# A change to a kernel

A Trainium2 kernel in raw Bass. Each change is traced through the code before it is run; then its result is given, and at the end why.

## The inputs

From the reference program:

~~~python
kernel_name = 'mk_xattn_ffn_d4_seqx_r8_9b6396'
~~~

The reference program's inputs, by name, type and shape:

~~~text
x: float32 [16, 128, 256]
ctx_512: float32 [16, 128, 64]
L0_xattn_Wc: float32 [256, 256]
L0_xattn_bc: float32 [256]
L0_ffn_router_w: float32 [2048, 256]
L0_ffn_router_b: float32 [2048]
L0_ffn_expert_w: float32 [8, 256, 256]
L0_ffn_expert_b: float32 [8, 256]
L1_xattn_Wq: float32 [2048, 256]
L1_xattn_w_kc_q: float32 [16, 128, 192]
L1_xattn_w_kc_kv: float32 [16, 128, 64]
L1_xattn_W_qr: float32 [16, 192, 64]
L1_xattn_W_kr: float32 [16, 64, 64]
L1_xattn_Wo: float32 [256, 2048]
L1_ffn_w_gate: float32 [704, 256]
L1_ffn_w_up: float32 [704, 256]
L1_ffn_w_down: float32 [256, 704]
L1_ffn_up_reorder_index: int32 [256]
L1_ffn_down_reorder_index: int32 [704]
L2_xattn_Wq: float32 [2048, 256]
L2_xattn_w_kc_q: float32 [16, 128, 192]
L2_xattn_w_kc_kv: float32 [16, 128, 64]
L2_xattn_W_qr: float32 [16, 192, 64]
L2_xattn_W_kr: float32 [16, 64, 64]
L2_xattn_Wo: float32 [256, 2048]
L2_ffn_gate_w: float32 [16, 256]
L2_ffn_u: float32 [1024, 256]
L2_ffn_g: float32 [1024, 256]
L2_ffn_d: float32 [256, 1024]
L3_xattn_Wq: float32 [256, 256]
L3_xattn_Wkv_expand: float32 [512, 64]
L3_xattn_Wout: float32 [256, 256]
L3_ffn_gate_w: float32 [256, 16]
L3_ffn_expert_bias: float32 [16]
L3_ffn_shared_gate_w: float32 [256, 128]
L3_ffn_shared_up_w: float32 [256, 128]
L3_ffn_shared_down_w: float32 [128, 256]
L3_ffn_experts_gate_up: float32 [16, 256, 256]
L3_ffn_experts_down: float32 [16, 128, 256]
~~~

## The kernel

This version passes the check below. Parts that the changes do not touch are left out, as marked.

~~~python
from contextlib import ExitStack
import numpy as np
import concourse.bass as bass
from concourse import mybir
F32 = mybir.dt.float32
BF16 = mybir.dt.bfloat16
I32 = mybir.dt.int32
ALU = mybir.AluOpType
ACT = mybir.ActivationFunctionType
AX = mybir.AxisListType
P = 128
TILES = 16
D = 256
KC = D // P
H = 16
# ... lines 16 to 22 left out
FF1 = 704
# ... lines 24 to 26 left out
FP8_MAX = 448.0
# ... lines 28 to 54 left out
        return np.repeat(np.sin(f), 2, axis=-1), np.repeat(np.cos(f), 2, axis=-1)
# ... lines 56 to 66 left out
class Steps:
    def __init__(self, eng, sem, per=0):
        self.eng, self.sem, self.per, self.i, self.k, self.base = eng, sem, per, 0, 0, 0
    def tile(self, i):
        self.i, self.k = i, 0
    def __call__(self, ins):
        self.k += 1
        ins.then_inc(self.sem, 1)
        self.eng.wait_ge(self.sem, self.i * self.per + (self.k + self.base))
    def go(self, ins):
        self.k += 1
        ins.then_inc(self.sem, 1)
        return self.k
    def need(self, k):
        self.eng.wait_ge(self.sem, self.i * self.per + (k + self.base))
    def end(self):
# ... lines 83 to 88 stand in the diff
    return ap.rearrange("p (k a) -> p k a", a=1).to_broadcast([ap.shape[0], ap.shape[1], n])
def build(nc, ins, out, stop=99):
    ctx = ExitStack()
    with ctx:
# ... lines 93 to 95 left out
        def sems(prefix, names):
            made = {n: scope[-1].enter_context(nc.semaphore(prefix + "_" + n)) for n in names.split()}
            owned.extend(made.values())
            return made
        cat, cn = const_layout()
        X = sb("X", [P, TILES, D])
# ... lines 102 to 105 left out
        xn = sb("xn", [P, D])
        xnT = sb("xnT", [P, KC, P])
# ... lines 108 to 113 left out
        vcur = sb("vcur", [P, H * 17])
        st6 = sb("st6", [P, 6])
        mv = sb("mv", [P, 2])
        vr = sb("vr", [P, 1])
        mhalf = sb("mhalf", [P, 1])
        rstd = sb("rstd", [P, 1])
        warm = sb("warm", [P, 1])
# ... lines 121 to 124 left out
        ps = ctx.enter_context(nc.psum_tensor("ps", [P, 8, 512], F32))
# ... lines 126 to 128 left out
        ident, ones, pair = const("ident"), const("ones"), const("pair")
        G = sems("g", "consts x ctx out half wl kv kvt kvs b w bs b3 one3")
        class Arena:
            def __init__(self, at=0):
                self.at = at
            def take(self, n, rows=P):
                a = arena[0:rows, self.at:self.at + n]
                self.at += n
                assert self.at <= ARN, self.at
                return a
        LN_STEPS = 1
        def norm_dve(dve, st, S, i):
            xt = row(X, i)
            dve.bn_stats(st6[:, :], xt).then_inc(S["bn"], 1)
            dve.wait_ge(S["bn"], i + 1)
            dve.sem_inc(S["seen"], 1)
            dve.bn_aggr(mv[:, :], st6[:, :]).then_inc(S["mv"], 1)
# ... lines 146 to 151 stand in the diff
            pool.tensor_tensor(rstd[:, :], vr[:, :], mhalf[:, :], ALU.pow).then_inc(S["rstd"], 1)
        def norm_pe(pe, S, i):
            pe.wait_ge(S["xn"], i + 1)
            for c in range(KC):
                t = pe.transpose(ps[:, 4, c * P:(c + 1) * P], xn[:, c * P:(c + 1) * P], ident)
            t.then_inc(S["xT"], 1)
        def norm_act(act, S, i):
            act.wait_ge(S["xT"], i + 1)
            act.activation(xnT[:, :, :], ps[:, 4, 0:KC * P].rearrange("p (c s) -> p c s", c=KC), ACT.Copy).then_inc(S["xnT"], 1)
        TAIL = "mx sub exp prT prTs pv rden cN cT cTs o xo"
        def softmax_dve(dve, S, i):
            for b in range(4):
                sc = ps[:, b, :].rearrange("p (k t) -> p k t", k=4)
                dve.wait_ge(S["sc"], 4 * i + (b + 1))
# ... lines 166 to 184 left out
            dve.tensor_tensor(row(X, i), ps[:, 7, 0:D], row(X, i), ALU.add).then_inc(S["xo"], 1)
# ... lines 186 to 196 left out
        def weigh_pe(pe, S, i, w, v_of):
# ... lines 198 to 203 left out
            for b in range(4):
                if b < 3:
                    turn(b + 1)
                pe.wait_ge(S["prTs"], 4 * i + (b + 1))
# ... lines 208 to 214 stand in the diff
            for q in range(n // g):
                pe.wait_ge(S["cN"], 4 * i + (4 if n == 2 else 2 * q + 2))
                for k in range(g):
                    c = q * g + k
                    t = pe.transpose(ps[:, 5 + q, k * P:(k + 1) * P], cN[:, c * P:(c + 1) * P], ident)
                t.then_inc(S["cT"], 1)
            for q in range(n // g):
                pe.wait_ge(S["cTs"], (n // g) * i + (q + 1))
# ... lines 223 to 242 stand in the diff
                front(i + 2)
            step(LAST - 1)
            divide_dve(dve, S, LAST, w, cN_of)
            add_out_dve(dve, S, LAST)
            dve.wait_ge(S["xo"], TILES)
        def gpsimd_order(pool, S, front, dst, src):
            def values(i):
# ... lines 250 to 263 stand in the diff
                prT_act(act, S, i, 1)
                exp_act(act, S, i, scale, 3)
                prT_act(act, S, i, 2)
                prT_act(act, S, i, 3)
            def step(i):
# ... lines 269 to 278 stand in the diff
                front(i + 2)
# ... lines 280 to 292 stand in the diff
            scores(LAST)
            project(LAST - 1, True)
            weigh(LAST)
            project(LAST, False)
        NORM = "bn seen mv var rstd xn xT xnT sc dve"
        with nc.Block() as block:
# ... lines 299 to 302 left out
            def _(sp):
                sp.dma_start(C[:, :], ins["consts"]).then_inc(G["consts"], 16)
                sp.dma_start(CTX[:, :, :], ins["ctx"]).then_inc(G["ctx"], 16)
                sp.dma_start(X[:, :, :], ins["x"]).then_inc(G["x"], 16)
# ... lines 307 to 341 left out
        A = Arena(AFTER_A0)
# ... lines 343 to 358 left out
        def split_bias(pool):
            st = Steps(pool, G["bs"])
            pool.memset(ones3, 1.0).then_inc(G["one3"], 1)
            pool.wait_ge(G["b"], 32)
            for k in range(3):
                st(pool.tensor_copy(parts[:, k, :, :], b16))
# ... lines 365 to 374 stand in the diff
            with nc.Block() as block:
                @block.sync
                def _(sp):
                    sp.dma_start(rep, ins["ctx_rep"]).then_inc(S["w"], 16)
                    sp.dma_start(wc, ins["w0c"]).then_inc(S["w"], 16)
                    sp.dma_start(bc, ins["b0c"]).then_inc(S["w"], 16)
                    load_f0(sp)
                @block.gpsimd
                def _(pool):
                    v4 = va.rearrange("p t (g n) -> p t g n", g=4)
                    pool.wait_ge(G["ctx"], 16)
                    pool.memset(v4[:, :, :, 16:17], 1.0).then_inc(S["pl"], 1)
                    for g in range(4):
# ... lines 388 to 408 stand in the diff
                    def scores(i):
                        pe.wait_ge(S["xnT"], i + 1)
                        pe.wait_ge(S["kd"], 2 * i + 2)
                        for j in range(4):
                            r = slice(32 * j, 32 * j + 32)
                            if not first(i):
                                pe.wait_ge(S["cN"], 4 * i + (j - 3))
                            for c in range(2):
                                t = pe.matmul(ps[:, j, c * 256:(c + 1) * 256], xnT[r, c, :],
                                              kcur[r, c * 256:(c + 1) * 256], start=True, stop=True)
                            t.then_inc(S["sc"], 1)
                    def weigh(i):
# ... lines 421 to 428 stand in the diff
            def experts(n):
                return A.take(n * D).rearrange("p (e o) -> p e o", e=n)
            xTs = [xnT[:, :, :], A.take(KC * P).rearrange("p (c s) -> p c s", c=KC)]
# ... lines 432 to 440 left out
            def bc(ap, n):
                return ap.rearrange("p (a o) -> p a o", a=1).to_broadcast([P, n, D])
            def steps(eng, body):
                body(0, 0)
                body(1, 1)
                with eng.Fori(0, (TILES - 4) // 2) as k:
                    for u in range(2):
# ... lines 448 to 455 stand in the diff
                    def body(i, u):
                        if not last(i, 2):
                            norm_pool(pool, S, i + 2)
                        pool.wait_ge(S["m1"], i + 1)
                        if not (type(i) is int and i < 2):
                            pool.wait_ge(S["ce"], E0 * i - E0)
                        pool.sem_inc(S["pl"], 1)
                        pool.tensor_tensor(EX[u], L[u], bc(hi1, E0), ALU.subtract).then_inc(S["sub"], 1)
                        pool.wait_ge(S["ex"], i + 1)
                        pool.sem_inc(S["pl"], 1)
                        pool.tensor_tensor(df, df, ones[:, 0:1].to_broadcast([P, D]), ALU.add).then_inc(S["ex1"], 1)
                        pool.wait_ge(S["mask"], i + 1)
                        pool.wait_ge(S["exps"], i + 1)
                        pool.sem_inc(S["pl"], 1)
# ... lines 470 to 474 left out
                def _(pe):
# ... lines 476 to 493 left out
                    def logits(i, u):
                        pe.wait_ge(S["xnT"], i + 1)
                        def free(q):
# ... lines 497 to 499 left out
                    def outputs(i, u):
                        def free(q):
# ... lines 502 to 523 left out
                            act.sem_inc(S["seen"], 1)
# ... lines 525 to 551 left out
                        dve.sem_inc(S["seen"], 1)
                        dve.bn_aggr(mv[:, :], st6[:, :]).then_inc(S["mv"], 1)
                        dve.wait_ge(S["mv"], i + 1)
                        dve.tensor_scalar(vr[:, :], mv[:, 1:2], EPS, None, ALU.add).then_inc(S["var"], 1)
# ... lines 556 to 559 left out
                        dve.tensor_scalar(xn[:, :], row(X, i), mv[:, 0:1], rstd[:, 0:1], ALU.subtract, ALU.mult).then_inc(S["xn"], 1)
# ... lines 561 to 615 left out
        def latent_attn(layer):
# ... lines 617 to 695 left out
            with nc.Block() as block:
# ... lines 697 to 703 stand in the diff
                            for g in range(G8):
                                pool.wait_ge(S["qp"], G8 * i + (g + 1))
                                if g >= 2:
                                    pool.wait_ge(S["r"], G8 * i + (g - 1))
                                for f in range(2):
                                    t = pool.tensor_tensor(qr2[:, g % 2, f, :, :], qc[:, g % 2, f, :, :], qs[:, g % 2, 1 - f, :, :], ALU.add)
                                t.then_inc(S["qs"], 1)
                    gpsimd_order(pool, S, front, vcur[:, 0:DC + 1], KVA)
                @block.vector
                def _(dve):
                    cN_v = cN[:, :].rearrange("p (a k v d) -> p a k v d", a=2, k=4, v=2)
# ... lines 715 to 721 stand in the diff
                                dve.wait_ge(S["ql"], G8 * i + (g + 1))
                                if g >= 2:
                                    dve.wait_ge(S["qs"], G8 * i + (g - 1))
                                for f in range(2):
                                    dve.tensor_tensor(qc[:, g % 2, f, :, :], q[:, f, :, :], tab("cosq", f), ALU.mult)
                                    t = dve.tensor_tensor(qs[:, g % 2, f, :, :], q[:, f, :, :], tab("sinq", f), ALU.mult)
                                t.then_inc(S["qp"], 1)
                        else:
                            dve.wait_ge(S["r"], 2 * i + 2)
                            dve.tensor_copy(rT[:, 4:8, :], ps[:, 6, :].rearrange("p (m s) -> p m s", m=4)).then_inc(S["rTs"], 1)
                    attn_vector(dve, S, front, lambda i: None, DC + 1, lambda b: cN_v[:, b // 2, :, b % 2, :])
# ... lines 733 to 739 stand in the diff
                    attn_scalar(act, S, front, 1.0, 8)
                @block.tensor
                def _(pe):
# ... lines 743 to 751 left out
                    def rotated(i, g):
                        pe.wait_ge(S["qs"], G8 * i + (g + 1))
                        for k in range(2):
                            for f in range(2):
                                t = pe.matmul(ps[DC * k:DC * k + DC, 6 + g // 4, (g % 4) * P:(g % 4 + 1) * P], dm[:, f, 2 * g + k, :],
# ... lines 757 to 763 stand in the diff
                            for g in range(1, G8):
                                queries(i, g)
                                rotated(i, g - 1)
                            rotated(i, G8 - 1)
                        else:
                            for q in range(2):
                                for k in range(4):
                                    for c in range(KC):
                                        m = 4 * q + k
                                        t = pe.matmul(ps[:, 5 + q, k * P:(k + 1) * P], af[:, c * 1024 + m * P:c * 1024 + (m + 1) * P], xnT[:, c, :],
                                                      start=(c == 0), stop=(c == KC - 1))
                                t.then_inc(S["r"], 1)
                    def scores(i):
                        pe.wait_ge(S["rTs"], 2 * i + 2)
                        pe.wait_ge(S["kc"], i + 1)
                        for a in range(2):
                            if not first(i):
                                pe.wait_ge(S["cN"], 4 * i + (2 * a - 2))
                            for k in range(4):
                                for v in range(2):
                                    r = slice(DC * v, DC * v + DC)
                                    t = pe.matmul(ps[:, 2 * a + v, k * P:(k + 1) * P], rT[r, 4 * a + k, :], kcur[r, 0:P], start=True, stop=True)
                                    if k == 3:
                                        t.then_inc(S["sc"], 1)
# ... lines 788 to 794 stand in the diff
            A = Arena()
            idx = A.take(FC1).bitcast(I32)
            nat = {n: A.take(FC1 * D).rearrange("p (c n) -> p c n", c=FC1) for n in "gu"}
            nat["d"] = A.take(KC * FF1).rearrange("p (c n) -> p c n", c=KC)
            V = A.take(FC1 * D)
            M = A.take(FC1 * D)
            Q = A.take(FC1 * D // 2).bitcast(BF16)
            qT = {n: A.take(KC * FF1 // 2).bitcast(BF16).rearrange("p (c n) -> p c n", c=KC) for n in "gu"}
            qT["d"] = A.take(FC1 * D // 2).bitcast(BF16).rearrange("p (c n) -> p c n", c=FC1)
            ws = {"g": A.take(FF1), "u": A.take(FF1), "d": A.take(D)}
            dg = A.take(FC1 * P)
# ... lines 806 to 809 left out
            xqT = A.take(KC * P // 2).bitcast(BF16).rearrange("p (c s) -> p c s", c=KC)
            sm = A.take(8)
            psb = ps[:, :, :].rearrange("p b n -> p (b n)").bitcast(BF16)
            def quantise(dve, st, dst, v, m):
                st(dve.tensor_scalar(m.bitcast(I32), v.bitcast(I32), 0x7F800000, None, ALU.bitwise_and))
                st(dve.tensor_scalar(m, m, 2.0 ** -6, 1.5 * 2.0 ** 20, ALU.max, ALU.mult))
                st(dve.tensor_tensor(v, v, m, ALU.add))
                return dve.tensor_tensor(dst, v, m, ALU.subtract)
            with nc.Block() as block:
# ... lines 819 to 877 left out
                def _(act):
                    for k, n in enumerate("dgu"):
# ... lines 880 to 882 left out
                        act.activation(ws[n], flat[:, 0:w], ACT.Copy).then_inc(S["bcs"], 1)
                        act.wait_ge(S["qT"], k + 1)
                        if n == "d":
                            act.activation(qT["d"][:, 0:FC1 - 1, :], psb[:, 0:(FC1 - 1) * D].rearrange("p (c n) -> p c n", n=D), ACT.Copy)
                            act.activation(qT["d"][0:FL1, FC1 - 1, :], psb[0:FL1, (FC1 - 1) * D:FC1 * D], ACT.Copy).then_inc(S["qTs"], 1)
                        else:
                            act.activation(qT[n], psb[:, 0:2048].rearrange("p (c n) -> p c n", c=2)[:, :, 0:FF1], ACT.Copy).then_inc(S["qTs"], 1)
                    act.wait_ge(S["qTs"], 3)
            with nc.Block() as block:
                @block.gpsimd
                def _(pool):
                    with pool.Fori(0, TILES) as i:
                        norm_pool(pool, S, i)
                @block.vector
                def _(dve):
                    st = Steps(dve, S["dve2"], 17)
                    xq = Q[:, 0:D]
                    tq = Q[:, D:D + FF1]
                    G_, U_ = GU[:, 0:FF1], GU[:, FF1:2 * FF1]
                    with dve.Fori(0, TILES) as i:
                        st.tile(i)
                        norm_dve(dve, st, S, i)
                        dve.wait_ge(S["xn"], i + 1)
                        st(dve.tensor_reduce(sm[:, 0:1], xn[:, :], AX.X, ALU.max, apply_absolute_value=True))
                        st(dve.tensor_scalar(sm[:, 0:1], sm[:, 0:1], 1.0 / FP8_MAX, None, ALU.mult))
                        st(dve.reciprocal(sm[:, 1:2], sm[:, 0:1]))
                        st(dve.tensor_scalar(V[:, 0:D], xn[:, :], sm[:, 1:2], None, ALU.mult))
                        quantise(dve, st, xq, V[:, 0:D], M[:, 0:D]).then_inc(S["xq"], 1)
                        dve.wait_ge(S["gu"], i + 1)
                        dve.scalar_tensor_tensor(G_, ps[:, 0:2, :].rearrange("p b n -> p (b n)")[:, 0:FF1], sm[:, 0:1], ws["g"], ALU.mult, ALU.mult).then_inc(S["sgu"], 1)
                        st(dve.scalar_tensor_tensor(U_, ps[:, 2:4, :].rearrange("p b n -> p (b n)")[:, 0:FF1], sm[:, 0:1], ws["u"], ALU.mult, ALU.mult))
                        dve.wait_ge(S["sil"], i + 1)
                        st(dve.tensor_tensor(U_, G_, U_, ALU.mult))
                        st(dve.tensor_reduce(sm[:, 2:3], U_, AX.X, ALU.max, apply_absolute_value=True))
                        st(dve.tensor_scalar(sm[:, 2:3], sm[:, 2:3], 1.0 / FP8_MAX, None, ALU.mult))
                        st(dve.reciprocal(sm[:, 3:4], sm[:, 2:3]))
                        st(dve.tensor_scalar(V[:, 0:FF1], U_, sm[:, 3:4], None, ALU.mult))
                        quantise(dve, st, tq, V[:, 0:FF1], M[:, 0:FF1]).then_inc(S["tq"], 1)
                        dve.wait_ge(S["o"], i + 1)
                        st(dve.scalar_tensor_tensor(V[:, 0:D], ps[:, 7, 0:D], sm[:, 2:3], ws["d"], ALU.mult, ALU.mult))
                        dve.tensor_tensor(row(X, i), row(X, i), V[:, 0:D], ALU.add).then_inc(S["xo"], 1)
                        dve.wait_ge(S["xo"], i + 1)
                        st.end()
                @block.tensor
                def _(pe):
                    with pe.Fori(0, TILES) as i:
                        pe.wait_ge(S["xq"], i + 1)
                        for c in range(KC):
                            t = pe.transpose(psb[:, 4096 + c * P:4096 + (c + 1) * P], Q[:, c * P:(c + 1) * P], idb)
                        t.then_inc(S["xqT"], 1)
                        pe.wait_ge(S["xqTs"], i + 1)
                        for q, n in enumerate("gu"):
                            for a, b in ((0, 512), (512, FF1)):
                                for c in range(KC):
                                    t = pe.matmul(ps[:, 2 * q + a // 512, 0:b - a], xqT[:, c, :], qT[n][:, c, a:b], start=(c == 0), stop=(c == KC - 1))
                        t.then_inc(S["gu"], 1)
                        pe.wait_ge(S["tq"], i + 1)
                        for c in range(FC1):
                            h = P if c < FC1 - 1 else FL1
                            t = pe.transpose(psb[0:h, 5120 + c * P:5120 + (c + 1) * P], Q[:, D + c * P:D + c * P + h], idb)
                        t.then_inc(S["tT"], 1)
                        pe.wait_ge(S["tTs"], 2 * i + 2)
                        for c in range(FC1):
                            h = P if c < FC1 - 1 else FL1
                            t = pe.matmul(ps[:, 7, 0:D], tqT[0:h, c, :], qT["d"][0:h, c, :], start=(c == 0), stop=(c == FC1 - 1))
                        t.then_inc(S["o"], 1)
                @block.scalar
                def _(act):
                    act.activation(warm[:, :], warm[:, :], ACT.Silu).then_inc(S["warm"], 1)
                    with act.Fori(0, TILES) as i:
                        act.wait_ge(S["xqT"], i + 1)
                        act.activation(xqT, psb[:, 4096:4096 + KC * P].rearrange("p (c s) -> p c s", c=KC), ACT.Copy).then_inc(S["xqTs"], 1)
                        act.wait_ge(S["sgu"], i + 1)
                        act.activation(GU[:, 0:FF1], GU[:, 0:FF1], ACT.Silu).then_inc(S["sil"], 1)
                        act.wait_ge(S["tT"], i + 1)
                        act.activation(tqT[:, 0:FC1 - 1, :], psb[:, 5120:5120 + (FC1 - 1) * P].rearrange("p (c s) -> p c s", s=P), ACT.Copy).then_inc(S["tTs"], 1)
                        act.activation(tqT[0:FL1, FC1 - 1, :], psb[0:FL1, 5120 + (FC1 - 1) * P:5120 + FC1 * P], ACT.Copy).then_inc(S["tTs"], 1)
        GT = 4
        GN = GT * P
        def route(layer, S, XT, LG, gw):
            with nc.Block() as block:
                @block.gpsimd
                def _(pool):
                    with pool.Fori(0, TILES) as i:
                        norm_pool(pool, S, i)
                @block.vector
                def _(dve):
                    with dve.Fori(0, TILES) as i:
                        norm_dve(dve, None, S, i)
                        dve.wait_ge(S["lg"], i + 1)
                        dve.tensor_copy(row(LG, i), ps[:, 5, 0:E2]).then_inc(S["lgs"], 1)
# ... lines 974 to 989 left out
        def top_two(dve, st, Z, s1, s2, w, m1, m2, top):
            first = const("first").rearrange("p (a e) -> p a e", a=1).to_broadcast([P, TILES, E2])
# ... lines 992 to 1001 left out
        def layer2_ffn():
# ... lines 1003 to 1008 left out
            V, m, eq, gt = (A.take(P) for _ in range(4))
            T, cand, add = (A.take(1).bitcast(I32) for _ in range(3))
# ... lines 1011 to 1099 left out
            with nc.Block() as block:
# ... lines 1101 to 1131 left out
                def _(dve):
                    st = Steps(dve, S["q"], 8)
                    with dve.Fori(0, TILES // GT) as i:
                        st.tile(i)
                        for b in range(8):
                            z = 3 * (b % 2)
                            dve.wait_ge(S["sil"], 8 * i + (b + 1))
# ... lines 1139 to 1142 left out
                        for k in range(GT):
                            dve.wait_ge(S["o"], GT * i + (k + 1))
                            xk = X[:, bass.ds(i * GT + k, 1), :].rearrange("p a n -> p (a n)")
                            dve.tensor_tensor(xk, ps[:, 6 + k % 2, 0:D], xk, ALU.add).then_inc(S["xo"], 1)
# ... lines 1147 to 1153 stand in the diff
            ct = A.take(TILES * P, DC).rearrange("p (t s) -> p t s", t=TILES)
            idb = A.take(P // 2).bitcast(BF16)
            cab = A.take(P).bitcast(BF16).rearrange("p (k t) -> p k t", k=2)
            qT = A.take(KC * P).rearrange("p (c s) -> p c s", c=KC)
            kd = kcur[:, :].rearrange("p (c v s) -> p c v s", c=2, v=2)
            ccur = rT[0:DC, 0, :]
            v17 = vcur[:, :].rearrange("p (h n) -> p h n", h=H)
            with nc.Block() as block:
# ... lines 1162 to 1166 left out
                def _(pool):
                    pool.memset(v17[:, :, 16:17], 1.0).then_inc(S["on"], 1)
# ... lines 1169 to 1174 stand in the diff
                        front(i + 1)
                @block.vector
                def _(dve):
                    dve.tensor_copy(idb, ident).then_inc(S["on"], 1)
                    dve.tensor_copy(cab, const("causal").rearrange("p (a t) -> p a t", a=1).to_broadcast([P, 2, P])).then_inc(S["on"], 1)
                    cN_v = cN[:, 0:D].rearrange("p (c j v d) -> p c j v d", c=2, j=4, v=2)
                    dve.wait_ge(S["on"], 3)
# ... lines 1182 to 1192 stand in the diff
                            act.activation(kd[:, :, v, :], ps[:, 5, KC * P:2 * KC * P].rearrange("p (c s) -> p c s", c=KC), ACT.Copy,
                                           scale=pair[:, v:v + 1]).then_inc(S["kd"], 1)
                    attn_scalar(act, S, front, 0.25, 2)
                @block.tensor
                def _(pe):
# ... lines 1198 to 1204 stand in the diff
                        pe.matmul(ps[:, 6, 0:D], ccur, wv, start=True, stop=True).then_inc(S["v"], 1)
                        pe.wait_ge(S["xnT"], i + 1)
                        for m in range(2):
                            for c in range(KC):
                                pe.matmul(ps[:, 5, m * P:(m + 1) * P], wq[:, c * D + m * P:c * D + (m + 1) * P], xnT[:, c, :], start=(c == 0), stop=(c == KC - 1))
                        for m in range(2):
                            t = pe.matmul(ps[:, 5, (2 + m) * P:(3 + m) * P], wk[:, m * P:(m + 1) * P], ccur, start=True, stop=True)
                        t.then_inc(S["qk"], 1)
                    def scores(i):
                        pe.wait_ge(S["qks"], i + 1)
                        pe.wait_ge(S["kd"], 2 * i + 2)
                        for j in range(4):
# ... lines 1217 to 1219 left out
                            for c in range(2):
                                o = ps[:, j, c * 256:(c + 1) * 256]
                                pe.matmul(o, qT[r, c, :], kcur[r, c * 256:(c + 1) * 256], start=True, stop=False)
                                t = pe.matmul(o, idb, cab, start=False, stop=True)
                            t.then_inc(S["sc"], 1)
# ... lines 1225 to 1231 stand in the diff
            A = Arena()
            gw = A.take(KC * E2)
# ... lines 1234 to 1237 left out
            gu = A.take(KC * E2 * 2 * FF3).rearrange("p (c e n) -> p c e n", c=KC, e=E2)
            dn = A.take(E2 * D).rearrange("p (e n) -> p e n", e=E2)
            sgu = A.take(KC * 2 * FF3).rearrange("p (c n) -> p c n", c=KC)
# ... lines 1241 to 1279 left out
                    def down(i, e):
                        pe.wait_ge(S["h"], NE * i + (e + 1))
                        if e >= 2:
                            pe.wait_ge(S["xo"], NE * i + (e - 1))
                        wt = dn[:, e, :] if e < E2 else sdn
                        for k in range(GT):
                            t = pe.matmul(ps[:, 4 + 2 * (e % 2) + k // 2, (k % 2) * D:(k % 2 + 1) * D], HT[:, e % 2, k * P:(k + 1) * P], wt, start=True, stop=True)
                        t.then_inc(S["o"], 1)
# ... lines 1288 to 1348 left out
        with nc.Block() as block:
            @block.sync
            def _(sp):
                sp.dma_start(out, X[:, :, :]).then_inc(G["out"], 16)
                sp.wait_ge(G["out"], 16)
STOP = 8
def kernel(**inputs):
    import concourse.bacc as _bacc
    from concourse.bass_utils import run_bass_kernel_spmd as _run
    g = {k: np.asarray(v) for k, v in inputs.items()}
# ... lines 1359 to 1361 left out
    a = {"x": g["x"].transpose(1, 0, 2), "consts": const_values(), "ctx": g["ctx_512"].transpose(1, 0, 2)}
# ... lines 1363 to 1369 stand in the diff
    a["b0e"] = g["L0_ffn_expert_b"].reshape(1, -1)
# ... lines 1371 to 1399 left out
~~~

## The check

Each version is built for the chip and then run in the instruction-level simulator with its race detector on. The run must end, and the outputs must be finite and agree with the reference within bounds. A version can fail by a data race, a semaphore race, a deadlock, NaN or inf, wrong values, a read of memory that it has not written, or a refusal by the build. The simulator fills memory that was never written with NaN and refuses most reads of bytes that still belong to an earlier tile.

## Change 1, to the kernel above

~~~diff
--- before.py
+++ after.py
@@ -83,6 +83,8 @@
         assert self.k == self.per, (self.k, self.per)
 def first(i):
     return type(i) is int and i == 0
+def last(i, ahead):
+    return type(i) is int and i + ahead >= TILES
 def row(t, i):
     return t[:, bass.ds(i, 1), :].rearrange("p a n -> p (a n)")
 def cols(ap, n):
@@ -146,6 +148,8 @@
             dve.wait_ge(S["mv"], i + 1)
             dve.tensor_scalar(vr[:, :], mv[:, 1:2], EPS, None, ALU.add).then_inc(S["var"], 1)
             dve.wait_ge(S["rstd"], i + 1)
+            if not first(i):
+                dve.wait_ge(S["xT"], i)
             dve.tensor_scalar(xn[:, :], xt, mv[:, 0:1], rstd[:, 0:1], ALU.subtract, ALU.mult).then_inc(S["xn"], 1)
         def norm_pool(pool, S, i):
             pool.wait_ge(S["var"], i + 1)
@@ -208,7 +212,7 @@
                 for k in range(4):
                     t = pe.matmul(ps[:, b, k * w:(k + 1) * w], prT[:, 4 * b + k, :], v_of(b, k), start=True, stop=True)
                 t.then_inc(S["pv"], 1)
-        def project_pe(pe, S, i, n, wout, free=None, bias=None):
+        def project_pe(pe, S, i, n, wout, free=None):
             g = min(n, 4)
             if free is not None:
                 free()
@@ -223,20 +227,22 @@
                 for k in range(g):
                     c = q * g + k
                     t = pe.matmul(ps[:, 7, 0:D], cT[:, c * P:(c + 1) * P], wout[:, c * D:(c + 1) * D],
-                                  start=(c == 0), stop=(c == n - 1 and bias is None))
-            if bias is not None:
-                t = pe.matmul(ps[:, 7, 0:D], ones[0:1, :], bias, start=False, stop=True)
+                                  start=(c == 0), stop=(c == n - 1))
             t.then_inc(S["o"], 1)
         LAST = TILES - 1
         def attn_vector(dve, S, front, after, w, cN_of):
             def step(i):
+                if not last(i, 2):
+                    norm_dve(dve, None, S, i + 2)
                 divide_dve(dve, S, i, w, cN_of)
                 after(i + 1)
                 softmax_dve(dve, S, i + 1)
                 add_out_dve(dve, S, i)
+            norm_dve(dve, None, S, 0)
             front(0)
             after(0)
             softmax_dve(dve, S, 0)
+            norm_dve(dve, None, S, 1)
             front(1)
             with dve.Fori(0, LAST - 1) as i:
                 step(i)
@@ -250,14 +256,17 @@
                 pool.wait_ge(S["pv"], 4 * i)
                 pool.sem_inc(S["seen2"], 1)
                 pool.tensor_copy(dst, row(src, i)).then_inc(S["vc"], 1)
+            norm_pool(pool, S, 0)
             front(0)
             pool.tensor_copy(dst, src[:, 0, :]).then_inc(S["vc"], 1)
+            norm_pool(pool, S, 1)
             front(1)
             with pool.Fori(0, LAST - 1) as i:
+                norm_pool(pool, S, i + 2)
                 values(i + 1)
                 front(i + 2)
             values(LAST)
-        def attn_scalar(act, S, front, scale, n):
+        def attn_scalar(act, S, front, scale, n, keys=lambda i: None):
             def weigh(i):
                 prT_act(act, S, i, 0)
                 exp_act(act, S, i, scale, 2)
@@ -269,10 +278,18 @@
                 weigh(i)
                 exp_act(act, S, i + 1, scale, 0)
                 exp_act(act, S, i + 1, scale, 1)
+                if not last(i, 2):
+                    norm_act(act, S, i + 2)
                 cT_act(act, S, i, n)
+                if not last(i, 2):
+                    keys(i + 2)
+            norm_act(act, S, 0)
+            keys(0)
             front(0)
             exp_act(act, S, 0, scale, 0)
             exp_act(act, S, 0, scale, 1)
+            norm_act(act, S, 1)
+            keys(1)
             front(1)
             with act.Fori(0, LAST - 1) as i:
                 step(i)
@@ -280,13 +297,16 @@
             step(LAST - 1)
             weigh(LAST)
             cT_act(act, S, LAST, n)
-        def attn_tensor(pe, front, scores, weigh, project):
+        def attn_tensor(pe, S, front, scores, weigh, project):
+            norm_pe(pe, S, 0)
             front(0)
             scores(0)
+            norm_pe(pe, S, 1)
             front(1)
             with pe.Fori(0, LAST - 1) as i:
                 weigh(i)
                 scores(i + 1)
+                norm_pe(pe, S, i + 2)
                 project(i, True)
                 front(i + 2)
             weigh(LAST - 1)
@@ -365,10 +385,10 @@
                 st(pool.tensor_tensor(b16, b16, parts[:, k, :, :], ALU.subtract))
             pool.wait_ge(G["one3"], 1)
         def layer0_attn():
-            S = sems("a0", NORM + " " + TAIL + " w kd pl vc seen2")
+            S = sems("a0", NORM + " " + TAIL + " w kd pl vc seen2 xb")
             A = Arena()
             wc = A.take(KC * D)
-            bc = A.take(D, 1)
+            bc = A.take(D)
             rep = A.take(KC * TILES * P).rearrange("p (c t s) -> p c t s", c=KC, t=TILES)
             va = A.take(TILES * 68).rearrange("p (t n) -> p t n", t=TILES)
             kd = kcur[:, :].rearrange("p (c v s) -> p c v s", c=2, v=2)
@@ -388,21 +408,25 @@
                         pool.tensor_copy(v4[:, :, g, 0:16], CTX[:, :, 16 * g:16 * g + 16]).then_inc(S["pl"], 1)
                     pool.wait_ge(S["pl"], 5)
                     split_bias(pool)
-                    gpsimd_order(pool, S, lambda i: norm_pool(pool, S, i), vcur[:, 0:68], va)
+                    pool.wait_ge(S["w"], 48)
+                    def front(i):
+                        pool.wait_ge(S["xn"], i + 1)
+                        pool.sem_inc(S["seen2"], 1)
+                        pool.tensor_tensor(row(X, i), row(X, i), bc, ALU.add).then_inc(S["xb"], 1)
+                    gpsimd_order(pool, S, front, vcur[:, 0:68], va)
                 @block.vector
                 def _(dve):
                     dve.wait_ge(G["x"], 16)
                     cN_v = cN[:, 0:D].rearrange("p (c j v d) -> p c j v d", c=2, j=4, v=2)
-                    attn_vector(dve, S, lambda i: norm_dve(dve, None, S, i), lambda i: None, 17, lambda b: cN_v[:, :, b, :, :])
+                    attn_vector(dve, S, lambda i: None, lambda i: dve.wait_ge(S["xb"], i + 1), 17, lambda b: cN_v[:, :, b, :, :])
                 @block.scalar
                 def _(act):
                     act.wait_ge(S["w"], 48)
-                    def front(i):
-                        norm_act(act, S, i)
+                    def keys(i):
                         src = rep[:, :, bass.ds(i, 1), :].rearrange("p c a s -> p c (a s)")
                         for v in range(2):
                             act.activation(kd[:, :, v, :], src, ACT.Copy, scale=pair[:, v:v + 1]).then_inc(S["kd"], 1)
-                    attn_scalar(act, S, front, 0.25, 2)
+                    attn_scalar(act, S, lambda i: None, 0.25, 2, keys)
                 @block.tensor
                 def _(pe):
                     pe.wait_ge(S["w"], 48)
@@ -421,8 +445,7 @@
                         pe.wait_ge(S["vc"], i + 1)
                         weigh_pe(pe, S, i, 17,
                                  lambda j, k: vcur[:, 17 * ((8 * (k // 2) + 2 * j) // 4):17 * ((8 * (k // 2) + 2 * j) // 4) + 17])
-                    attn_tensor(pe, lambda i: norm_pe(pe, S, i), scores, weigh,
-                                lambda i, free: project_pe(pe, S, i, 2, wc, None, bc))
+                    attn_tensor(pe, S, lambda i: None, scores, weigh, lambda i, free: project_pe(pe, S, i, 2, wc))
         def layer0_ffn():
             S = sems("f0", "bn seen mv var rstd xn xT xnT lg lgs net m1 d ex sub exps me mask ex1 wt fin ce eo xo pl")
             A = Arena(AFTER_F0)
@@ -448,8 +471,6 @@
                         body(2 * k + (2 + u), u)
                 body(TILES - 2, 0)
                 body(TILES - 1, 1)
-            def last(i, ahead):
-                return type(i) is int and i + ahead >= TILES
             with nc.Block() as block:
                 @block.gpsimd
                 def _(pool):
@@ -697,7 +718,8 @@
                 @block.gpsimd
                 def _(pool):
                     def front(i):
-                        norm_pool(pool, S, i)
+                        if not first(i):
+                            pool.wait_ge(S["sc"], 4 * i)
                         pool.sem_inc(S["seen2"], 1)
                         pool.tensor_copy(kcur[:, 0:P], row(KVT, i)).then_inc(S["kc"], 1)
                         if rot:
@@ -715,7 +737,6 @@
                     def tab(name, f):
                         return const(name, HQ)[:, f * P:(f + 1) * P].rearrange("p (a s) -> p a s", a=1).to_broadcast([HQ, 2, P])
                     def front(i):
-                        norm_dve(dve, None, S, i)
                         if rot:
                             for g in range(G8):
                                 q = ps[0:HQ, 4 + g % 2, :].rearrange("p (f k s) -> p f k s", f=2, k=2)
@@ -733,7 +754,6 @@
                 @block.scalar
                 def _(act):
                     def front(i):
-                        norm_act(act, S, i)
                         for q in range(2 if rot else 1):
                             act.wait_ge(S["r"], G8 * i + (4 * q + 4) if rot else 2 * i + 1)
                             act.activation(rT[:, 4 * q:4 * q + 4, :], ps[:, (6 if rot else 5) + q, :].rearrange("p (m s) -> p m s", m=4), ACT.Copy).then_inc(S["rTs"], 1)
@@ -757,7 +777,6 @@
                                               qr2[:, g % 2, f, k, :], start=(f == 0), stop=(f == 1))
                         t.then_inc(S["r"], 1)
                     def front(i):
-                        norm_pe(pe, S, i)
                         pe.wait_ge(S["xnT"], i + 1)
                         if rot:
                             queries(i, 0)
@@ -788,7 +807,7 @@
                     def weigh(i):
                         pe.wait_ge(S["vc"], i + 1)
                         weigh_pe(pe, S, i, DC + 1, lambda b, k: vcur[:, 0:DC + 1])
-                    attn_tensor(pe, front, scores, weigh,
+                    attn_tensor(pe, S, front, scores, weigh,
                                 lambda i, free: project_pe(pe, S, i, 8, bf, (lambda: pe.wait_ge(S["rTs"], 2 * i + 4)) if free else None))
         def layer1_ffn():
             S = sems("f1", NORM + " warm dve2 idx wd ga pq qT qTs dg bc bcs ax xq xqT xqTs gu sgu sil ts tq tT tTs o xo")
@@ -1147,7 +1166,7 @@
                         dve.wait_ge(S["xo"], GT * i + GT)
                         st.end()
         def layer3_attn():
-            S = sems("a3", "seen bn mv var rstd xn xT xnT sc dve " + TAIL + " w kd cc qk qks v vs on")
+            S = sems("a3", "seen bn mv var rstd xn xT xnT sc dve " + TAIL + " w kd cc qk qks v vs on seen2")
             A = Arena()
             wq, wo = A.take(KC * D), A.take(KC * D)
             wk, wv = A.take(D, DC), A.take(D, DC)
@@ -1169,6 +1188,9 @@
                     pool.wait_ge(S["w"], 80)
                     def front(i):
                         norm_pool(pool, S, i)
+                        if not first(i):
+                            pool.wait_ge(S["qk"], i)
+                            pool.sem_inc(S["seen2"], 1)
                         pool.tensor_copy(ccur, row(ct, i)).then_inc(S["cc"], 1)
                     front(0)
                     with pool.Fori(0, TILES - 1) as i:
@@ -1182,11 +1204,10 @@
                     def after(i):
                         dve.wait_ge(S["v"], i + 1)
                         dve.tensor_copy(v17[:, :, 0:16], ps[:, 6, 0:D].rearrange("p (h n) -> p h n", h=H)).then_inc(S["vs"], 1)
-                    attn_vector(dve, S, lambda i: norm_dve(dve, None, S, i), after, 17, lambda b: cN_v[:, :, b, :, :])
+                    attn_vector(dve, S, lambda i: None, after, 17, lambda b: cN_v[:, :, b, :, :])
                 @block.scalar
                 def _(act):
                     def front(i):
-                        norm_act(act, S, i)
                         act.wait_ge(S["qk"], i + 1)
                         act.activation(qT, ps[:, 5, 0:KC * P].rearrange("p (c s) -> p c s", c=KC), ACT.Copy).then_inc(S["qks"], 1)
                         for v in range(2):
@@ -1198,7 +1219,6 @@
                     pe.wait_ge(S["w"], 80)
                     pe.wait_ge(S["on"], 3)
                     def front(i):
-                        norm_pe(pe, S, i)
                         pe.wait_ge(S["cc"], i + 1)
                         if not first(i):
                             pe.wait_ge(S["vs"], i)
@@ -1225,7 +1245,7 @@
                     def weigh(i):
                         pe.wait_ge(S["vs"], i + 1)
                         weigh_pe(pe, S, i, 17, lambda j, k: v17[:, 8 * (k // 2) + 2 * j + k % 2, :])
-                    attn_tensor(pe, front, scores, weigh,
+                    attn_tensor(pe, S, front, scores, weigh,
                                 lambda i, free: project_pe(pe, S, i, 2, wo, (lambda: pe.wait_ge(S["kd"], 2 * i + 4)) if free else None))
         def layer3_ffn():
             S = sems("f3", "seen bn mv var rstd xn xT xnT dve w xt lg lgs ex g u sil h o xo warm")
@@ -1363,7 +1383,7 @@
     ct = g["ctx_512"].transpose(2, 0, 1)
     a["ctx_rep"] = np.repeat(ct.reshape(2, 2, 1, 16, TILES, P), 4, axis=2).reshape(2, P, TILES, P).transpose(1, 0, 2, 3)
     a["w0c"] = rows(g["L0_xattn_Wc"].T)
-    a["b0c"] = g["L0_xattn_bc"][None, :]
+    a["b0c"] = np.broadcast_to(g["L0_xattn_bc"][None, :], (P, D)).copy()
     a["w0r"] = rows(g["L0_ffn_router_w"].reshape(D, E0, D).transpose(2, 1, 0).reshape(D, -1))
     a["b0r"] = g["L0_ffn_router_b"].reshape(D, E0).T.reshape(1, -1)
     a["w0e"] = rows(g["L0_ffn_expert_w"].transpose(2, 0, 1).reshape(D, -1))
~~~

### Trace

1. Hunks in order.
- `last` moves to module level.
- `norm_dve` gains a wait on `S["xT"]` for i before it writes `xn`.
- `project_pe` loses its bias matmul into bank 7.
- `attn_vector`, `gpsimd_order`, `attn_scalar` and `attn_tensor` take over the norm calls (`st6`, `mv`, `vr`, `rstd`, `xn`, `xnT`, bank 4). `attn_scalar` gains `keys`; `attn_tensor` gains `S`.
- Layer 0: new semaphore `xb`, `bc` becomes 128 rows, Pool adds `bc` into `row(X, i)`, and key copies become `keys`.
- Layer 0 ffn: the local `last` is removed.
- Layer 1 attention: fronts lose their norms; Pool waits on `sc` before writing `kcur`.
- Layer 3 attention: `seen2` is new, Pool waits on `qk` before writing `ccur`, fronts lose their norms.
- Host: `b0c` is broadcast to (P, D).

2. `last`: is the name there for its users? It is module level and reads the global `TILES`; the layer 0 ffn call `last(i, 2)` resolves to it. For i = 14, 14 + 2 >= 16 skips the norm. Loop trips 0 to 13 cover norms 2 to 15, and the peeled calls give 0 and 1. Sixteen norms on each engine, so the counts agree.

3. Layer 0 vector and Pool, first trips. Vector: norm 0, then `after(0)` waits `xb` >= 1. Pool: `norm_pool` 0 waits `var` >= 1, then `front(0)` waits `xn` >= 1, then adds `bc` and raises `xb` to 1. No cycle. Vector then does softmax 0, norm 1, and the loop trip 0: norm 2, divide 0, `after(1)` needing `xb` >= 2, which Pool's `front(1)` supplies before its loop. Pool trip 0 begins with `norm_pool` 2, met by vector's norm 2, then `values(1)` on `pv` >= 4, then `front(2)` on `xn` >= 3. At trip 13 the same pattern holds with norm 15 and `xb` 16 from `front(15)`. `step(14)` waits `after(15)`, `xb` >= 16, and closes.

4. Is the X addition ordered with its neighbours? Row i is last read before it by the `xn` instruction, and Pool waits `xn` >= i + 1. Row i is next touched by `add_out_dve(i)`, which follows `after(i)` with `xb` >= i + 1. The norm has already used the unbiased row, so the sum is x + attention + bias. The operands are SBUF on GpSimd, which is legal, and Pool waits `S["w"]` >= 48 so `bc` has arrived. `bc` takes D columns as before, now on all rows, and the host supplies (P, D).

5. Bank 4 and `xnT`. Does `norm_pe(i + 2)` overwrite bank 4 while ACT still reads it for i + 1? In layer 0, `scores(i + 1)` just before it waits `xnT` >= i + 2, after that read. In layers 1 and 3, `front(i + 1)` waits the same count. Does `norm_act(i + 2)` overwrite `xnT` under matmuls? It waits `xT` >= i + 3 from transposes issued after those matmuls on TensorE; the Trainium skill's TensorE page states that matmuls complete in program order. The banks of `turn` are in left-out lines; what is printed is that `weigh_pe` waits `prTs` up to 4i + 4, so ACT's prT evacuations precede `norm_pe(i + 2)`.

6. ACT against TensorE in layer 0. ACT trip i: weigh i, two exps of i + 1, `norm_act(i + 2)`, `cT_act(i)`, `keys(i + 2)`. TensorE: weigh i, scores i + 1, `norm_pe(i + 2)`, project i. `scores(i + 1)` needs `kd` >= 2i + 4, raised by `keys(i + 1)` one trip earlier. `norm_act(i + 2)` is fed before `project(i)` asks for `cTs`. `keys(i + 2)` overwrites `kcur` only after `xT` >= i + 3, hence after `scores(i + 1)`. Ordered both ways.

7. Layer 1 Pool: `front(1)` waits `sc` >= 4, given by `scores(0)`, which needs only `kc` >= 1. Trip i waits `sc` >= 4(i + 2) from `scores(i + 1)`, which needs `kc` >= i + 2, already raised. Layer 3: `front(1)` waits `qk` >= 1, from TensorE `front(0)` on `cc` >= 1. Neither one loops back.

8. The new `xT` wait sits in a shared helper. Which callers have an `xT` producer? In the attention blocks, `norm_pe` raises it through `t.then_inc(S["xT"], 1)`: norm i waits `xT` >= i, and `norm_pe(i - 1)` comes earlier on TensorE. In `route` the TensorE lines are left out.

9. `layer1_ffn` also calls `norm_dve(dve, st, S, i)` inside `dve.Fori(0, TILES)`. There `i` is a loop variable, so `first(i)` is false and the wait is always emitted: `xT` >= i. `S` is `sems("f1", NORM + ...)`, so the name `xT` exists and the build has no missing key. Who raises it? The whole token block is printed. TensorE there transposes `Q` and raises `xqT`, `gu`, `tT`, `o`; ACT raises `warm`, `xqTs`, `sil`, `tTs`; Pool runs only `norm_pool`, which raises `rstd`. No `norm_pe` is called. This FFN quantises `xn` on vector and transposes `xq`, so `xn` never goes to TensorE.

10. By hand: trip 0 waits `xT` >= 0 and passes; it runs to `xo` = 1. Trip 1: `bn`, `mv`, `var` rise, Pool gives `rstd` = 2, then vector waits `xT` >= 1 with `xT` at 0. TensorE waits `xq` >= 2, ACT waits `xqT` >= 2, Pool waits `var` >= 3. Nothing remains that can raise `xT`.

11. Could the preparation block of f1, lines 819 to 877, raise it? Those lines are partly left out. The printed scalar part waits `qT` and raises `qTs` and `bcs`. To free all trips, the left-out lines would have to bring `xT` to 15 before the token loop, and that block quantises weights, not `xn`. Nothing printed does so.

12. Would something else stop the run earlier? Layers 0 and 1 attention traced clean for order and values in steps 3 to 7. The vector's own reuse of `mv` and `rstd` is also separated: norm i + 2 follows softmax i + 1, whose `sc` wait implies `xn` i + 1 is complete. The layer 0 FFN keeps its own norm code.

13. Weighing: the unfed `xT` wait in `layer1_ffn` stops vector at tile 1 on every schedule, while no race was found ahead of it. The expected first failure is a hang in the layer 1 FFN.

Verdict before the run: it deadlocks (chance of passing: 4 in 100).

### Result

The version deadlocked.

~~~text
DeadlockException: Deadlock detected!
simulate(): machine quiescent with 44 timeline(s) still parked — deadlock:
  core 0 I-3043: parked on SemWait { wait: SyncWait { sync_type: semaphore, id: 203, ant_name: Some("f1_var"), wait_mode: sem_ge_reg, wait_value: None, wait_reg: Some("Pool_tmp_3040") }, receive_overhead_ns: 35 }
  core 0 I-3069: parked on SemWait { wait: SyncWait { sync_type: semaphore, id: 206, ant_name: Some("f1_xT"), wait_mode: sem_ge_reg, wait_value: None, wait_reg: Some("DVE_DVE___fori_3048_i_snap_3051") }, receive_overhead_ns: 7 }
  core 0 I-3161: parked on SemWait { wait: SyncWait { sync_type: semaphore, id: 222, ant_name: Some("f1_xq"), wait_mode: sem_ge_reg, wait_value: None, wait_reg: Some("PE_tmp_3158") }, receive_overhead_ns: 29 }
[cut]
~~~

## Trying a fix

Steps 9 and 10 found this fault. I-3069 is vector parked on `f1_xT`, whose count nothing printed raises in that block. I-3043 (`f1_var`, Pool) and I-3161 (`f1_xq`, TensorE) wait behind it. The list is cut after three of 44 entries. The wait has to stay off where `xn` never reaches TensorE.

~~~diff
--- before.py
+++ after.py
@@ -140,5 +140,5 @@
                 return a
         LN_STEPS = 1
-        def norm_dve(dve, st, S, i):
+        def norm_dve(dve, st, S, i, turned=True):
             xt = row(X, i)
             dve.bn_stats(st6[:, :], xt).then_inc(S["bn"], 1)
@@ -149,5 +149,5 @@
             dve.tensor_scalar(vr[:, :], mv[:, 1:2], EPS, None, ALU.add).then_inc(S["var"], 1)
             dve.wait_ge(S["rstd"], i + 1)
-            if not first(i):
+            if turned and not first(i):
                 dve.wait_ge(S["xT"], i)
             dve.tensor_scalar(xn[:, :], xt, mv[:, 0:1], rstd[:, 0:1], ALU.subtract, ALU.mult).then_inc(S["xn"], 1)
@@ -921,5 +921,5 @@
                     with dve.Fori(0, TILES) as i:
                         st.tile(i)
-                        norm_dve(dve, st, S, i)
+                        norm_dve(dve, st, S, i, False)
                         dve.wait_ge(S["xn"], i + 1)
                         st(dve.tensor_reduce(sm[:, 0:1], xn[:, :], AX.X, ALU.max, apply_absolute_value=True))
~~~

Without the wait, the token loop can pass tile 1. Its only printed readers of `xn` are two vector instructions inside `st(...)`, each waited for before the next tile, so no overwrite is exposed. The attention calls keep the wait. `route` keeps it too, and its left-out TensorE lines likely raise `xT`. The remaining risk is a fault in layers 2 and 3 that the hang hid, or a semaphore race on `xb`; passing is the likelier outcome. Chance of passing: 83 in 100.

The patched version passed the check.

The patched version passes, so no tile of that block needs `xT` for its `xn` overwrite in the simulator (it was not run on a chip). The patch cures the fault: one caller drops a wait that nothing feeds, every other call keeps the change's wait, and no order is added. The forecast's guess that the left-out TensorE lines of `route` raise `xT` agrees with this run. No other printed caller needs the new argument.

## Why change 1 failed

The rule comes from the code: a wait needs increments that bring its semaphore to the count it asks for, and this must hold for every block that calls a shared helper. `NORM` creates the semaphore in `layer1_ffn`, so the build accepts the name. Before the change `norm_dve` had no such wait, and the `st(...)` waits already put this block's reads of `xn` before the next write. A chip would hang too, by the code: no instruction of the token block raises the semaphore, and the run shows that the left-out preparation lines do not raise it far enough.

The trace in hindsight. Steps 9 and 10 decided it: the helper's other caller, then tile 1 by hand.

Step 12 is false in "norm i + 2 follows softmax i + 1": in `step(i)` `norm_dve(dve, None, S, i + 2)` comes first and `softmax_dve(dve, S, i + 1)` later. In layer 0 Pool's `pool.wait_ge(S["xn"], i + 1)` in `front` keeps the `rstd` overwrite behind its reader.

Step 1 is false in "fronts lose their norms" for layer 3: Pool's front keeps `norm_pool(pool, S, i)`.

Step 7 is false in "needs only `kc` >= 1": layer 1's `scores(0)` also waits `rTs` >= 2. What Pool owes that chain (`rstd` from `norm_pool(pool, S, 0)` and, where `rot` holds, `qs` from `front(0)`) is raised before `front(1)` waits, so no cycle follows.

Step 11 rested on the left-out preparation lines; the result settles that they do not raise `xT` far enough. Steps 5 and 8 also leaned on left-out lines. The failing run did not reach the later `route` blocks; the patched version ran to its end with the wait still in them.

To carry over. When a wait is added to a helper shared by several blocks, check for each calling block that some engine, there or in an earlier block, raises that semaphore to the count that the wait asks for; a name present in the block's semaphore list does not show it.
